# A change to a kernel

A Trainium2 kernel in raw Bass. Each change is traced through the code before it is run; then its result is given, and at the end why.

## The inputs

From the reference program:

~~~python
kernel_name = 'mk_sandwich_d1_jaxref_r8_6a6fe5'
~~~

The reference program's inputs, by name, type and shape:

~~~text
L0_attn_x: float32 [4, 512, 128]
L0_attn_w_qkv: float32 [384, 128]
L0_attn_w_out: float32 [128, 128]
L0_ffn_router_w: float32 [128, 8]
L0_ffn_w1: float32 [8, 128, 128]
L0_ffn_w2: float32 [8, 128, 128]
L0_ffn_shared_gate_up: float32 [128, 256]
L0_ffn_shared_down: float32 [128, 128]
L0_ffn_shared_gate_w: float32 [128, 1]
~~~

## The kernel

This version passes the check below. Parts that the changes do not touch are left out, as marked.

~~~python
import math
from contextlib import ExitStack
import concourse.bass as bass
from concourse import mybir
F32 = mybir.dt.float32
F32R = mybir.dt.float32r
U32 = mybir.dt.uint32
ACT = mybir.ActivationFunctionType
ALU = mybir.AluOpType
AX = mybir.AxisListType
P = 128
B, T, D = 4, 512, 128
NT = T // P
HT = NT // 2
TH = T // 2
H, HD = 16, 8
G = 4
HG = H // G
KEYS = 64
KB = NT * KEYS
KH = KB // 2
KBUF = 3
PARTS = 3
SNAKE = 23
E = 8
RC = E + 2
VW = 32
QSCALE = float(HD) ** -0.5
EPS = 1e-5
ADDED = 4
TANH = 4
MROW = 96
C_ID = 0
C_HM = C_ID + P
C_ONE = C_HM + HG
C_VM = C_ONE + G * HG
C_IO = C_VM + 2
C_GM = C_IO + E
C_END = C_GM + G
def hidden_bank(n):
    if n == E + 4:
        return 1
    return 4 + n % 2 if n < E + 2 else (2, 4, 3)[(n - E - 2) % 3]
def output_bank(m, tile=0):
    if m == (E + 1) * B - 1 and tile >= HT:
        return 0
    return (3, 0)[m % 2] if m < E + 1 else 5 + (m - E - 1) % 3
def scalar_k(b, k):
    return k in ((-1, 1, 3) if b == B - 1 else (-1, 1, 3, 5))
def weighted(m, tiles=NT):
    b, k = m // (E + 1), m % (E + 1) - 1
    mine = [(c, j) for c in range(B) for j in range(-1, E) if scalar_k(c, j) == scalar_k(b, k)]
    return "yb" if scalar_k(b, k) else "ya", NT * mine.index((b, k)) + tiles
def made(b, k):
    if b == 0:
        return ("sh0", k + 2) if k < TANH else ("sh", k - TANH + 1)
    return "sh", E - TANH + (E + 1) * (b - 1) + k + 2
def program(nc, x, w_qkvT, w_outT, router_w, w1, w2, gate_up, down, gate_w, xp, consts, out):
    with ExitStack() as ctx:
        def sb(name, shape, dt=F32):
            return ctx.enter_context(nc.sbuf_tensor(name, shape, dt))
        def sem(name):
            return ctx.enter_context(nc.semaphore(name))
        cst = sb("cst", [P, C_END])
        sel = sb("sel", [P, G, 4, 32], F32R)
        X = sb("X", [P, B, NT, D])
        XP = sb("XP", [P, B, NT, D])
        XN = sb("XN", [P, 2, NT, D])
# ... lines 69 to 84 left out
        Y = sb("Y", [P, NT, D])
        O = sb("O", [P, 2, NT, D])
        oT = sb("oT", [P, T])
        TR = XP
        X3 = sb("X3", [P, NT, D])
        XH = sb("XH", [P, B, T], F32R)
        XL = sb("XL", [P, B, T], F32R)
# ... lines 92 to 108 left out
        FO = XN
        LG = sb("LG", [P, B, NT, RC])
        DL = sb("DL", [P, B, NT, E + 1])
        EX = sb("EX", [P, B, NT, E + 1])
        EZ = sb("EZ", [P, B, NT])
        PB = sb("PB", [P, B, NT, E])
        M8 = sb("M8", [P, B, NT, 8])
        I8 = sb("I8", [P, B, NT, 8], U32)
        EQ = sb("EQ", [P, B, 2, NT, E])
        CW = sb("CW", [P, B, NT, E])
        nmx = sb("nmx", [P, B, 3, NT])
        SG = sb("SG", [P, B, NT])
        mh = sb("mh", [P, B, NT])
        ST = sb("ST", [P, 4, B, NT, 6])
        MV = sb("MV", [P, 4, B, NT, 2])
        VE = sb("VE", [P, 4, B, NT])
        RS = sb("RS", [P, 4, B, NT])
        NM = sb("NM", [P, 4, B, NT])
        nhalf = sb("nhalf", [P, NT])
        warm = sb("warm", [P, 1])
        base = sb("base", [P, NT, E + 1])
        ps = [ctx.enter_context(nc.psum_tensor(f"bank{i}", [P, 512], F32)) for i in range(8)]
        S1, S2 = ps[0:2], ps[2:4]
        PA, PBk = ps[4], ps[5]
        PC, PD = ps[6], ps[7]
        names = ("yz selz ld_cst ld_wqkv ld_wout ld_w1 ld_w2 ld_gu ld_dwn ld_rw "
                 "selr vzero vones mzero nhalf_set base_set "
                 "w1hs w1ls guhs guls rwhs rwls rwz rwsz "
                 "xn xT_ps xT qc xk qh ql kc kh kl v_ps vb ks_ps ks kb_d kf ksf "
                 "s1 mx mq mT_ps mev_a mev_d s2 ex pv avc at rd on oT_ps oTs y tr x3n x3T_ps x3h x3l rt lg "
                 "nx dl ez sm iv pb m8 i8 eq eqs cw sg "
                 "yc h th_s sh0 sh hp ys ya yb pa fa f1 f2 mh_s fo cen trm").split()
        S = {n: sem(n) for n in names}
        ld_x = [sem(f"ld_x{b}") for b in range(B)]
        ld_xp = [sem(f"ld_xp{b}") for b in range(B)]
        st, ag, ve, pw, nm = ([sem(f"{n}{k}") for k in range(4)] for n in ("st", "ag", "ve", "pw", "nm"))
        stored = [sem(f"stored{b}") for b in range(B)]
        ld_x0 = [sem(f"ld_x0_{h}") for h in range(2)]
        k_in = [sem(f"k_in{b}") for b in range(B)]
        q_in = [sem(f"q_in{b}") for b in range(B)]
        q_in0 = [sem(f"q_in0_{h}") for h in range(2)]
        ident = cst[:, C_ID:C_ID + P]
        x_v = x.rearrange("b (t p) d -> b p t d", p=P)
        xp_v = xp.rearrange("b (t p) d -> b p t d", p=P)
        out_v = out.rearrange("b (t p) d -> b p t d", p=P)
        def bank(t, n, w=P):
            return t[:, 0:n * w].rearrange("p (n w) -> p n w", n=n)
        def y_bank(b):
            return PA if b + 1 < B - 1 else S1[0]
        def x3_bank(b):
            return PA if b + 2 < B - 1 else S1[1]
        def s2_bank(n):
            return n % 2 if n < 8 * (B - 1) else 0
        def wait_made(engine, b, k):
            name, value = made(b, k)
            engine.wait_ge(S[name], value)
        def wait_weighted(engine, m):
            name, value = weighted(m)
            engine.wait_ge(S[name], value)
        block = ctx.enter_context(nc.Block())
        @block.sync
        def _(sp):
# ... lines 171 to 175 left out
            def q_place_0(h):
                for j in range(PARTS):
                    sp.wait_ge(S["ql" if j == 2 else "qh"], h + 1)
                    part = (qcl if j == 2 else qch)[:, TH * h:TH * (h + 1)]
                    sp.dma_start(Qs[32 * j:32 * j + 32, 0, :, TH * h:TH * (h + 1)].bitcast(F32),
                                 part.bitcast(F32)).then_inc(q_in0[h], 16)
            def q_place(b):
                if b >= 2:
                    sp.wait_ge(S["s2"], 8 * (b - 1))
                for j in range(PARTS):
                    sp.wait_ge(S["ql" if j == 2 else "qh"], b + 2)
                    sp.dma_start(Qs[32 * j:32 * j + 32, b % 2].bitcast(F32),
                                 (qcl if j == 2 else qch)[:].bitcast(F32)).then_inc(q_in[b], 16)
            def k_place(b, j):
                if b >= KBUF:
                    sp.wait_ge(S["s2"], 8 * (b - KBUF + 1))
                else:
                    sp.wait_ge(S["kf"], NT * b)
                sp.wait_ge(S["kl" if j == 1 else "kh"], b + 2)
                for h in range(HG):
                    sp.dma_start(Kb[32 * j + HD * h:32 * j + HD * (h + 1), b % KBUF, :, :, h].bitcast(F32),
                                 (kcl if j == 1 else kch)[32 * h:32 * (h + 1)].bitcast(F32)).then_inc(k_in[b], 16)
# ... lines 198 to 206 left out
            for j in (0, 2, 1):
                k_place(2, j)
            sp.dma_start(X[:, 0], x_v[0]).then_inc(ld_x[0], 16)
            q_place(2)
            for b in range(1, B):
                sp.dma_start(X[:, b], x_v[b]).then_inc(ld_x[b], 16)
            sp.dma_start(w2n[:], w2.rearrange("e f d -> f e d")).then_inc(S["ld_w2"], 16)
            sp.dma_start(dwn[:], down).then_inc(S["ld_dwn"], 16)
# ... lines 215 to 227 left out
        def _(pool):
            nc.gpsimd.memset(nhalf[:], -0.5).then_inc(S["nhalf_set"], 1)
            nc.gpsimd.memset(base[:, :, 0:E], math.e).then_inc(S["base_set"], 1)
            nc.gpsimd.memset(base[:, :, E:E + 1], 1 / math.e).then_inc(S["base_set"], 1)
            nc.gpsimd.memset(rwn[:, E + 1:RC], 0.0).then_inc(S["rwz"], 1)
            nc.gpsimd.memset(Vb[:], 0.0).then_inc(S["vzero"], 1)
            pool.wait_ge(S["vzero"], 1)
            for j in range(2):
                for u in range(2):
                    nc.gpsimd.memset(Vb[KEYS * j:KEYS * (j + 1), u, :, :, 2 * HD + j:2 * HD + j + 1],
                                     1.0).then_inc(S["vones"], 1)
            def w_low(lo, full, hi, hs_, n, signal):
                pool.wait_ge(hs_, n)
                nc.gpsimd.tensor_tensor(lo, full, hi.bitcast(F32), ALU.subtract).then_inc(signal, 1)
            def key_fill(u, s):
                nc.gpsimd.tensor_copy(Kb[:, u, :, s], cst[:, C_ONE:C_ONE + G * HG].rearrange(
                    "p (g h) -> p g h", g=G).unsqueeze(3).to_broadcast([P, G, HG, KEYS])).then_inc(S["kf"], 1)
            def key_columns(b):
                if b >= 1:
                    pool.wait_ge(S["v_ps"], b)
                pool.wait_ge(S["xT"], b + 2)
                nc.gpsimd.tensor_copy(
                    xk[:].rearrange("p s (two k) -> p s two k", two=2),
                    xT[:, 0:T:2].rearrange("p (s k) -> p s k", s=NT).unsqueeze(2)
                    .to_broadcast([P, NT, 2, KEYS])).then_inc(S["xk"], 1)
            def router_exp(b):
                pool.wait_ge(S["base_set"], 2)
                pool.wait_ge(S["dl"], 2 * (b + 1))
                nc.gpsimd.tensor_tensor(EX[:, b], base[:], DL[:, b], ALU.pow).then_inc(S["ez"], 2)
            def powers_0(h):
                t0, t1 = HT * h, HT * (h + 1)
                pool.wait_ge(ve[0], h + 1)
                if h == 0:
                    pool.wait_ge(S["nhalf_set"], 1)
                    pool.wait_ge(S["vones"], 4)
                nc.gpsimd.tensor_tensor(RS[:, 0, 0, t0:t1], VE[:, 0, 0, t0:t1], nhalf[:, t0:t1],
                                        ALU.pow).then_inc(pw[0], 1)
            def powers(k, b):
                pool.wait_ge(ve[k], b + 2 if k == 0 else b + 1)
                nc.gpsimd.tensor_tensor(RS[:, k, b], VE[:, k, b], nhalf[:], ALU.pow).then_inc(pw[k], 1)
            def router_low():
                w_low(rwl, rwn[:], rwh, S["rwhs"], 1, S["rwls"])
            def shared_low():
                w_low(gul[:], gun[:], guh[:], S["guhs"], 1, S["guls"])
            def experts_low():
                w_low(w1l[:], w1n[:], w1h[:], S["w1hs"], 1, S["w1ls"])
            def add_weighted(b):
                for j in (1, 2) if b < B - 1 else (1,):
                    pool.wait_ge(S["yb"], weighted((E + 1) * b + 2 * j + 2)[1])
                    if j == 2:
                        pool.wait_ge(S["pa"], 2 * b + 1)
                    nc.gpsimd.tensor_tensor(Tm[:, 0], Tm[:, 0], Tm[:, j], ALU.add).then_inc(S["pa"], 1)
            powers_0(0)
            powers_0(1)
            powers(0, 1)
            pool.wait_ge(S["ld_cst"], 16)
            for s in range(NT):
                key_fill(1, s)
            key_columns(0)
            key_columns(1)
            powers(0, 2)
            for s in range(NT):
                key_fill(2, s)
            router_low()
            shared_low()
            for i in range(B):
                if i >= 1:
                    powers(1, i - 1)
                if i + 2 < B:
                    key_columns(i + 2)
                if i == 0:
                    powers(0, 3)
                if i >= 1:
                    powers(2, i - 1)
                if i == B - 1:
                    add_weighted(0)
                if i == 1:
                    experts_low()
            router_exp(B - 2)
            for b in range(B - 1):
                powers(3, b)
                if b == 0:
                    powers(1, B - 1)
                    powers(2, B - 1)
                if b == 1:
                    router_exp(B - 1)
                add_weighted(b + 1)
            for h in range(2):
                pool.wait_ge(ve[3], B + h)
                nc.gpsimd.tensor_tensor(RS[:, 3, B - 1, HT * h:HT * (h + 1)], VE[:, 3, B - 1, HT * h:HT * (h + 1)],
                                        nhalf[:, 0:HT], ALU.pow).then_inc(pw[3], 1)
        @block.tensor
        def _(pe):
            mm, tp = nc.tensor.matmul, nc.tensor.transpose
            def warm_up(n, width, to=S1[0]):
                for _ in range(n):
                    mm(to[:, 0:width], Y[:, 0], Y[:].rearrange("p t d -> p (t d)")[:, 0:width], start=True, stop=True)
            def split3(out_, wh, wl, vh, vl):
                mm(out_, wh, vh, start=True, stop=False)
                mm(out_, wl, vh, start=False, stop=False)
                return mm(out_, wh, vl, start=False, stop=True)
            def x_T_0(h):
                if h == 0:
                    pe.wait_ge(S["ld_cst"], 16)
                for t in range(HT):
                    pe.wait_ge(S["xn"], HT * h + t + 1)
                    i = tp((PA, PBk)[h][:, t * P:(t + 1) * P], XN[:, 0, HT * h + t], ident)
                i.then_inc(S["xT_ps"], 1)
            def qkv_0(h):
                pe.wait_ge(S["xT"], h + 1)
                if h == 0:
                    pe.wait_ge(S["ld_wqkv"], 16)
                t0, t1 = TH * h, TH * (h + 1)
                mm((PD, S2[1])[h][:, 0:KH], wqkv_n[:, 1], xT[:, t0:t1:2], start=True, stop=True).then_inc(S["kc"], 1)
                mm((PC, S2[0])[h][:, 0:TH], wqkv_n[:, 0], xT[:, t0:t1], start=True, stop=True).then_inc(S["qc"], 1)
            def select_k_0(h):
                if h == 0:
                    pe.wait_ge(S["selr"], 1)
                pe.wait_ge(S["kh"], h + 1)
                pe.wait_ge(S["kl"], h + 1)
                for g in range(G):
                    o = (PA, PBk)[h][0:MROW, g * KH:(g + 1) * KH]
                    mm(o, sel[:, g, 0:3], kch[:, KH * h:KH * (h + 1)], start=True, stop=False)
                    i = mm(o, sel[:, g, 1:4], kcl[:, KH * h:KH * (h + 1)], start=False, stop=True)
                i.then_inc(S["ks_ps"], 1)
            def x_T(b):
                if b == 1:
                    pe.wait_ge(S["ks"], 1)
                else:
                    pe.wait_ge(S["kl"], b + 1)
                if b >= 3:
                    pe.wait_ge(S["yc"], b - 2)
                for t in range(NT):
                    pe.wait_ge(S["xn"], NT * b + t + 1)
                    i = tp(PA[:, t * P:(t + 1) * P], XN[:, b % 2, t], ident)
                i.then_inc(S["xT_ps"], 1)
            def q_project(b):
                pe.wait_ge(S["xT"], b + 2)
                pe.wait_ge(*((S["ks"], 2) if b == 1 else (S["vb"], 2 * b)))
                mm(PBk[:], wqkv_n[:, 0], xT[:], start=True, stop=True).then_inc(S["qc"], 1)
            def k_project(b):
                pe.wait_ge(S["xT"], b + 2)
                mm(PA[:, 0:KB], wqkv_n[:, 1], xT[:, 0:T:2], start=True, stop=True).then_inc(S["kc"], 1)
            def values(b):
                pe.wait_ge(*((S["ql"], b + 1) if b else (S["kl"], 1)))
                pe.wait_ge(S["xk"], b + 1)
                for s in range(NT):
                    i = mm((PBk if b else PD)[:, s * P:(s + 1) * P], xk[:, s], wqkv_n[:, 2], start=True, stop=True)
                i.then_inc(S["v_ps"], 1)
            def scores_q(b, s, halves=(0, 1)):
                for half in halves:
# ... lines 379 to 385 left out
                    if n >= 2:
                        pe.wait_ge(S["mx"], n - 1)
                    for j in range(2):
                        g = 2 * half + j
                        i = mm(S1[n % 2][:, j * 256:(j + 1) * 256], Qs[0:MROW, b % 2, g, s * P:(s + 1) * P],
                               Kb[0:MROW, b % KBUF, g, s], start=True, stop=True)
                    i.then_inc(S["s1"], 1)
            def max_T(b):
                pe.wait_ge(S["mq"], 2 * (b + 1))
                if b >= 1:
                    pe.wait_ge(S["avc"], NT * b)
                for s in range(NT):
                    i = tp(PC[:, s * P:(s + 1) * P], Mq[:, b % 2, s].bitcast(F32), ident)
                i.then_inc(S["mT_ps"], 1)
            def scores_k(b, s, halves=(0, 1)):
                for half in halves:
                    n = (b * NT + s) * 2 + half
                    pe.wait_ge(*((S["mev_d"], b + 1) if half else (S["mev_a"], 2 * b + 2)))
                    if s == 0 and half == 0:
                        if b == 0:
# ... lines 406 to 408 left out
                    if n >= 2:
                        pe.wait_ge(S["ex"], n if b == B - 1 else n - 1)
                    for j in range(4):
                        g, pr = 2 * half + j // 2, j % 2
                        i = mm(S2[s2_bank(n)][:, j * P:(j + 1) * P],
                               Kb[:, b % KBUF, g, s, 2 * pr:2 * pr + 2],
                               Qs[:, b % 2, g, s * P:(s + 1) * P], start=True, stop=True)
                    i.then_inc(S["s2"], 1)
            def attend(b, s):
                if s == 0:
                    pe.wait_ge(S["mev_a"], 2 * b + 2)
                if NT * b + s >= 1:
                    pe.wait_ge(S["avc"], NT * b + s)
                pe.wait_ge(S["vb"], 2 * (b + 1))
                pe.wait_ge(S["vones"], 4)
                for half in range(2):
                    n = (b * NT + s) * 2 + half
                    pe.wait_ge(S["ex"], n + 1)
                    for j in range(4):
                        i = mm(PC[j * VW:(j + 1) * VW, (s % 2) * 2 * P + half * P:(s % 2) * 2 * P + (half + 1) * P],
                               Vb[:, b % 2, s, half * 4 + j], Pr[:, n % 4, j], start=True, stop=True)
                i.then_inc(S["pv"], 1)
            def attend_T(b, s):
                pe.wait_ge(S["avc"], NT * b + s + 1)
                if s == 0:
                    pe.wait_ge(*((S["oTs"], b) if b else (S["vb"], 2)))
                if s == 2:
                    pe.wait_ge(S["on"], 2 * b + 1)
                for half in range(2):
                    c = (s % 2) * 2 * P + half * P
                    i = tp(PD[:, c:c + P], AVs[:, s % 2, half * P:(half + 1) * P], ident)
                i.then_inc(S["at"], 1)
            def output_T(b):
                pe.wait_ge(S["on"], 2 * (b + 1))
                for s in range(NT):
                    i = tp(PD[:, s * P:(s + 1) * P], O[:, b % 2, s], ident)
                i.then_inc(S["oT_ps"], 1)
# ... lines 446 to 458 left out
            def moe_in(b):
                pe.wait_ge(S["x3n"], NT * (b + 1))
                if b < B - 3:
                    pe.wait_ge(S["yc"], b + 2)
                else:
                    pe.wait_ge(S["mx"], 8 * B)
                if b == B - 1:
                    wait_made(pe, 1, 0)
                for s in range(NT):
                    i = tp(x3_bank(b)[:, s * P:(s + 1) * P], X3[:, s], ident)
                i.then_inc(S["x3T_ps"], 1)
            def router(b):
                pe.wait_ge(S["x3h"], b + 1)
                pe.wait_ge(S["x3l"], b + 1)
                pe.wait_ge(S["rwhs"], 1)
                pe.wait_ge(S["rwls"], 1)
                pe.wait_ge(S["rwsz"], 1)
                for s in range(NT):
                    xh, xl = XH[:, b, s * P:(s + 1) * P], XL[:, b, s * P:(s + 1) * P]
                    o = x3_bank(b)[:, s * 2 * RC:(s + 1) * 2 * RC]
                    mm(o, xh, rws[:, 0:2], start=True, stop=False)
                    i = mm(o, xl, rws[:, 1:3], start=False, stop=True)
                i.then_inc(S["rt"], 1)
# ... lines 482 to 581 left out
            def gate(b):
                if b == 0:
                    pe.wait_ge(S["guhs"], 1)
                    pe.wait_ge(S["guls"], 1)
                hidden((E + 2) * b, guh[:, 0], gul[:, 0], b)
            def up(b):
                hidden((E + 2) * b + 1, guh[:, 1], gul[:, 1], b)
            def expert_h(b, e):
                if b == 0 and e == 0:
                    pe.wait_ge(S["w1hs"], 1)
                    pe.wait_ge(S["w1ls"], 1)
                hidden((E + 2) * b + 2 + e, w1h[:, e], w1l[:, e], b)
            def shared_o(b):
                pe.wait_ge(S["hp"], b + 1)
                if b == 0:
                    pe.wait_ge(S["ld_dwn"], 16)
                outputs((E + 1) * b, (hs0 if b == 0 else hs)[:, 3], dwn[:])
            def expert_o(b, e):
                wait_made(pe, b, e)
                if b == 0 and e == 0:
                    pe.wait_ge(S["ld_w2"], 16)
                outputs((E + 1) * b + 1 + e, (hs0 if b == 0 else hs)[:, e % 3], w2n[:, e])
# ... lines 604 to 666 left out
        def _(act):
            A = nc.scalar.activation
            act.dma_start(XP[:, 0, 0:HT], xp_v[0][:, 0:HT]).then_inc(ld_x0[0], 16)
            act.dma_start(cst[:], consts).then_inc(S["ld_cst"], 16)
            def normalise_x_0(h):
                act.wait_ge(nm[0], h + 1)
                act.wait_ge(ld_x0[h], 16)
                for t in range(HT * h, HT * (h + 1)):
                    A(XN[:, 0, t], XP[:, 0, t], ACT.Identity, scale=RS[:, 0, 0, t:t + 1],
                      bias=NM[:, 0, 0, t:t + 1]).then_inc(S["xn"], 1)
            def x_copy_0(h):
                act.wait_ge(S["xT_ps"], h + 1)
                A(xT[:, TH * h:TH * (h + 1)], (PA, PBk)[h][:, 0:TH], ACT.Copy).then_inc(S["xT"], 1)
            def k_high_0(h):
                act.wait_ge(S["kc"], h + 1)
                A(kch[:, KH * h:KH * (h + 1)], (PD, S2[1])[h][:, 0:KH], ACT.Copy).then_inc(S["kh"], 1)
            def q_high_0(h):
                act.wait_ge(S["qc"], h + 1)
                A(qch[:, TH * h:TH * (h + 1)], (PC, S2[0])[h][:, 0:TH], ACT.Copy, scale=QSCALE).then_inc(S["qh"], 1)
            def k_rows_0(h):
                act.wait_ge(S["ks_ps"], h + 1)
                A(Ks[0:MROW, :, KH * h:KH * (h + 1)], (PA, PBk)[h][0:MROW, :].rearrange("p (g n) -> p g n", g=G),
                  ACT.Copy).then_inc(S["ks"], 1)
            def normalise_x(b, tiles=range(NT)):
                act.wait_ge(nm[0], b + 2)
                act.wait_ge(ld_xp[b], 16)
                if b >= 2:
                    act.wait_ge(S["xT_ps"], b)
                for t in tiles:
                    A(XN[:, b % 2, t], XP[:, b, t], ACT.Identity, scale=RS[:, 0, b, t:t + 1],
                      bias=NM[:, 0, b, t:t + 1]).then_inc(S["xn"], 1)
            def x_copy(b):
                act.wait_ge(S["xT_ps"], b + 2)
                act.wait_ge(*((S["qc"], 2) if b == 1 else (S["kc"], b + 1)))
                act.wait_ge(S["xk"], b)
                A(xT[:], PA[:], ACT.Copy).then_inc(S["xT"], 1)
            def max_rows(b, groups=(0, 1)):
                act.wait_ge(S["mT_ps"], b + 1)
                if b >= 2:
                    act.wait_ge(S["s2"], 8 * (b - 1))
                for g in groups:
                    A(Qs[MROW:P, b % 2, g], PC[MROW:P, 0:T], ACT.Copy).then_inc(S["mev_a"], 1)
            def q_place_1():
                for j in range(PARTS):
                    act.wait_ge(S["ql" if j == 2 else "qh"], 3)
                    act.dma_start(Qs[32 * j:32 * j + 32, 1].bitcast(F32),
                                  (qcl if j == 2 else qch)[:].bitcast(F32)).then_inc(q_in[1], 16)
            def q_high(b):
                act.wait_ge(S["qc"], b + 2)
                for done in q_in0 if b == 1 else (q_in[b - 1],):
                    act.wait_ge(done, 16 * PARTS)
                A(qch[:], PBk[:], ACT.Copy, scale=QSCALE).then_inc(S["qh"], 1)
            def k_high(b):
                act.wait_ge(S["kc"], b + 2)
                if b == 1:
                    act.wait_ge(S["ks_ps"], 2)
                else:
                    act.wait_ge(k_in[b - 1], 16 * PARTS * HG)
                A(kch[:], PA[:, 0:KB], ACT.Copy).then_inc(S["kh"], 1)
            def o_copy(b):
                act.wait_ge(S["oT_ps"], b + 1)
                if b >= 1:
                    act.wait_ge(S["y"], b)
                A(oT[:], PD[:], ACT.Copy).then_inc(S["oTs"], 1)
            def y_copy(b):
                act.wait_ge(S["y"], b + 1)
                if b >= 1:
                    act.wait_ge(S["tr"], NT * b)
                A(Y[:], bank(y_bank(b), NT), ACT.Copy).then_inc(S["yc"], 1)
            def v_blocks(b):
                act.wait_ge(S["v_ps"], b + 1)
                if b == 0:
                    act.wait_ge(S["vones"], 4)
                if b >= 2:
                    act.wait_ge(S["pv"], NT * (b - 1))
                v = (PBk if b else PD)[:].rearrange("p (j two c) -> p j two c", two=2, c=HD)
                o = Vb[:, b % 2].rearrange("p s j c -> p (s j) c")
                for j in range(2):
                    A(o[:, :, j * HD:(j + 1) * HD], v[:, :, j], ACT.Copy,
                      scale=cst[:, C_VM + j:C_VM + j + 1]).then_inc(S["vb"], 1)
            def attended(b, s):
                n = NT * b + s
                act.wait_ge(S["pv"], n + 1)
                if n >= 2:
                    act.wait_ge(S["at"], n - 1)
                A(AVs[:, s % 2], PC[:, (s % 2) * 2 * P:(s % 2 + 1) * 2 * P], ACT.Copy).then_inc(S["avc"], 1)
            def exps(b, s, halves=(0, 1)):
                for half in halves:
                    n = (b * NT + s) * 2 + half
                    act.wait_ge(S["s2"], n + 1)
                    if n >= 4:
                        act.wait_ge(S["pv"], (n - 4) // 2 + 1)
                    A(Pr[:, n % 4], bank(S2[s2_bank(n)], 4), ACT.Exp).then_inc(S["ex"], 1)
            def normalise_3(b, tiles=range(NT)):
                act.wait_ge(nm[2], b + 1)
                if b >= 1:
                    act.wait_ge(S["x3T_ps"], b)
                for t in tiles:
                    A(X3[:, t], TR[:, b, t], ACT.Identity, scale=RS[:, 2, b, t:t + 1],
                      bias=NM[:, 2, b, t:t + 1]).then_inc(S["x3n"], 1)
            def x3_high(b):
                act.wait_ge(S["x3T_ps"], b + 1)
                A(XH[:, b], x3_bank(b)[:], ACT.Copy).then_inc(S["x3h"], 1)
            def key_rows_fill():
                A(Ks[MROW:P], cst[MROW:P, C_GM:C_GM + G].unsqueeze(2).to_broadcast([P - MROW, G, KB]),
                  ACT.Copy).then_inc(S["ksf"], 1)
            def router_high():
                act.wait_ge(S["ld_rw"], 32)
                act.wait_ge(S["rwz"], 1)
                A(rwh, rwn[:], ACT.Copy).then_inc(S["rwhs"], 1)
            def shared_high():
                act.wait_ge(S["ld_gu"], 16)
                A(guh[:], gun[:], ACT.Copy).then_inc(S["guhs"], 1)
            def experts_high():
                act.wait_ge(S["ld_w1"], 16)
                A(w1h[:], w1n[:], ACT.Copy).then_inc(S["w1hs"], 1)
            def router_exp(b):
                act.wait_ge(S["dl"], 2 * (b + 1))
                A(EX[:, b, :, 0:E], DL[:, b, :, 0:E], ACT.Exp).then_inc(S["ez"], 1)
                A(EX[:, b, :, E:E + 1], DL[:, b, :, E:E + 1], ACT.Exp, scale=-1.0).then_inc(S["ez"], 1)
# ... lines 787 to 844 left out
            def tanh(k):
                n, m = (0, 0) if k < 0 else (k + 2, k + 1)
                act.wait_ge(S["h"], n + 1)
                if m == 0:
                    act.wait_ge(S["s2"], 8 * (B - 1))
                if m >= 2:
                    act.wait_ge(S["sh0"], m - 1)
                A(th[:, m % 2], ps[hidden_bank(n)][:], ACT.Tanh, scale=0.5).then_inc(S["th_s"], 1)
# ... lines 853 to 881 left out
            def last_shift():
                b = B - 1
                act.wait_ge(ve[2], B)
                for t in range(NT):
                    A(TR[:, b, t], TR[:, b, t], ACT.Identity, bias=NM[:, 1, b, t:t + 1]).then_inc(S["trm"], 1)
            def finish_out(b, t0=0, t1=NT):
                act.wait_ge(S["mh_s"], 2 * (b + 1) + (2 if t0 else 0))
                if b >= 2:
                    act.wait_ge(stored[b - 2], 16)
                for t in range(t0, t1):
                    act.wait_ge(S["f1"], NT * b + t + 1)
                    A(FO[:, b % 2, t], acc[:, b, t], ACT.Identity, bias=mh[:, b, t:t + 1]).then_inc(S["f2"], 1)
# ... lines 894 to 945 left out
        def _(dve):
            V = nc.vector
            def spread(k, b, tiles, t0=0, t1=NT):
                for t in range(t0, t1):
                    V.bn_stats(ST[:, k, b, t], tiles[t]).then_inc(st[k], 1)
            def gather(k, b, t0=0, t1=NT):
                for t in range(t0, t1):
                    dve.wait_ge(st[k], NT * b + t + 1)
                    V.bn_aggr(MV[:, k, b, t], ST[:, k, b, t]).then_inc(ag[k], 1)
                dve.wait_ge(ag[k], NT * b + t1)
                V.tensor_scalar(VE[:, k, b, t0:t1], MV[:, k, b, t0:t1, 1], EPS, None, ALU.add).then_inc(ve[k], 1)
            def stats(k, b, tiles, t0=0, t1=NT):
                spread(k, b, tiles, t0, t1)
                gather(k, b, t0, t1)
            def neg_mean_0(h):
                t0, t1 = HT * h, HT * (h + 1)
                dve.wait_ge(pw[0], h + 1)
                V.scalar_tensor_tensor(out=NM[:, 0, 0, t0:t1], in0=MV[:, 0, 0, t0:t1, 0], scalar=-1.0,
                                       in1=RS[:, 0, 0, t0:t1], op0=ALU.mult, op1=ALU.mult).then_inc(nm[0], 1)
            def k_low_0(h):
                n0, n1 = KH * h, KH * (h + 1)
                dve.wait_ge(S["kh"], h + 1)
                V.tensor_tensor(kcl[:, n0:n1], (PD, S2[1])[h][:, 0:KH], kch[:, n0:n1].bitcast(F32),
                                ALU.subtract).then_inc(S["kl"], 1)
            def q_low_0(h):
                t0, t1 = TH * h, TH * (h + 1)
                dve.wait_ge(S["qh"], h + 1)
                V.scalar_tensor_tensor(out=qcl[:, t0:t1], in0=(PC, S2[0])[h][:, 0:TH], scalar=QSCALE,
                                       in1=qch[:, t0:t1].bitcast(F32),
                                       op0=ALU.mult, op1=ALU.subtract).then_inc(S["ql"], 1)
            def k_blocks_0(h, heads):
                dve.wait_ge(S["ks"], h + 1)
                dve.wait_ge(S["ksf"], 1)
                for j in heads:
                    V.tensor_scalar(Kb[:, 0, :, HT * h:HT * (h + 1), j],
                                    Ks[:, :, KH * h:KH * (h + 1)].bitcast(F32)
                                    .rearrange("p g (s k) -> p g s k", k=KEYS),
                                    cst[:, C_HM + j:C_HM + j + 1], None, ALU.mult).then_inc(S["kb_d"], 1)
            def neg_mean(k, b):
                dve.wait_ge(pw[k], b + 2 if k == 0 else b + 1)
                V.scalar_tensor_tensor(out=NM[:, k, b], in0=MV[:, k, b, :, 0], scalar=-1.0, in1=RS[:, k, b],
                                       op0=ALU.mult, op1=ALU.mult).then_inc(nm[k], 1)
            def stats_0(h):
                dve.wait_ge(ld_x0[h], 16)
                stats(0, 0, [XP[:, 0, t] for t in range(NT)], HT * h, HT * (h + 1))
            def spread_x(b):
                dve.wait_ge(ld_xp[b], 16)
                spread(0, b, [XP[:, b, t] for t in range(NT)])
            def q_low(b):
                dve.wait_ge(S["qh"], b + 2)
                for done in q_in0 if b == 1 else (q_in[b - 1],):
                    dve.wait_ge(done, 16 * PARTS)
                V.scalar_tensor_tensor(out=qcl[:], in0=PBk[:], scalar=QSCALE, in1=qch[:].bitcast(F32),
                                       op0=ALU.mult, op1=ALU.subtract).then_inc(S["ql"], 1)
            def k_low(b):
                dve.wait_ge(S["kh"], b + 2)
                if b == 1:
                    dve.wait_ge(S["ks_ps"], 2)
                else:
                    dve.wait_ge(k_in[b - 1], 16 * PARTS * HG)
                V.tensor_tensor(kcl[:], PA[:, 0:KB], kch[:].bitcast(F32), ALU.subtract).then_inc(S["kl"], 1)
            def max_rows(b):
                dve.wait_ge(S["mev_a"], 2 * b + 1)
                if b >= 2:
                    dve.wait_ge(S["s2"], 8 * (b - 1))
                V.tensor_copy(Qs[MROW:P, b % 2, 2:4], Qs[MROW:P, b % 2, 0:1].bitcast(F32)
                              .to_broadcast([P - MROW, 2, T])).then_inc(S["mev_d"], 1)
            def maxima(b, s, halves=(0, 1)):
                for half in halves:
                    n = (b * NT + s) * 2 + half
                    dve.wait_ge(S["s1"], n + 1)
                    V.tensor_reduce(negm[:, b % 2, s, 8 * half:8 * half + 8], bank(S1[n % 2], 8, KEYS), AX.X,
                                    ALU.max, negate=True).then_inc(S["mx"], 1)
            def max_split(b):
                dve.wait_ge(S["mx"], 8 * (b + 1))
                if b == 0:
                    dve.wait_ge(S["mzero"], 1)
                V.tensor_copy(Mq[:, b % 2, :, MROW:MROW + H], negm[:, b % 2]).then_inc(S["mq"], 1)
                dve.wait_ge(S["mq"], 2 * b + 1)
                V.tensor_tensor(Mq[:, b % 2, :, MROW + H:P], negm[:, b % 2],
                                Mq[:, b % 2, :, MROW:MROW + H].bitcast(F32), ALU.subtract).then_inc(S["mq"], 1)
            def divide(b, c):
                dve.wait_ge(S["at"], NT * b + 2 * c + 2)
                o = PD[:].rearrange("p (j w) -> p j w", w=VW)
                V.reciprocal(rden[:, b % 2, c], o[:, :, 2 * HD:2 * HD + 2]).then_inc(S["rd"], 1)
                dve.wait_ge(S["rd"], 2 * b + c + 1)
                V.tensor_tensor(O[:, b % 2, 2 * c:2 * c + 2].rearrange("p s (j two d) -> p (s j) two d", two=2, d=HD),
                                o[:, :, 0:2 * HD].rearrange("p j (two d) -> p j two d", two=2),
                                rden[:, b % 2, c].unsqueeze(3).to_broadcast([P, H, 2, HD]),
                                ALU.mult).then_inc(S["on"], 1)
            def spread_y(b):
                dve.wait_ge(S["yc"], b + 1)
                spread(1, b, [Y[:, t] for t in range(NT)])
            def add_rows(b):
                dve.wait_ge(nm[1], b + 1)
                dve.wait_ge(S["xn"], NT * (b + 1))
                dve.wait_ge(ld_x[b], 16)
                for t in range(NT):
                    V.scalar_tensor_tensor(out=TR[:, b, t], in0=Y[:, t], scalar=RS[:, 1, b, t:t + 1],
                                           in1=X[:, b, t], op0=ALU.mult, op1=ALU.add).then_inc(S["tr"], 1)
            def spread_r(b):
                dve.wait_ge(S["tr"], NT * (b + 1))
                spread(2, b, [TR[:, b, t] for t in range(NT)])
            def x3_low(b):
                dve.wait_ge(S["x3h"], b + 1)
                V.tensor_tensor(XL[:, b], x3_bank(b)[:], XH[:, b].bitcast(F32), ALU.subtract).then_inc(S["x3l"], 1)
            def logits(b):
                dve.wait_ge(S["rt"], b + 1)
                V.tensor_reduce(LG[:, b], x3_bank(b)[:, 0:NT * 2 * RC].rearrange("p (t two c) -> p t c two", t=NT, two=2),
                                AX.X, ALU.add).then_inc(S["lg"], 1)
            def largest_logit(b):
                dve.wait_ge(S["lg"], b + 1)
                V.tensor_reduce(nmx[:, b, 0], LG[:, b, :, 0:E], AX.X, ALU.max, negate=True).then_inc(S["nx"], 1)
            def below_largest(b):
                dve.wait_ge(S["nx"], b + 1)
                V.tensor_tensor(DL[:, b, :, 0:E], LG[:, b, :, 0:E], nmx[:, b, 0].unsqueeze(2).to_broadcast([P, NT, E]),
                                ALU.add).then_inc(S["dl"], 1)
                V.tensor_copy(DL[:, b, :, E:E + 1], LG[:, b, :, E:E + 1]).then_inc(S["dl"], 1)
            def wide(a):
                return a.unsqueeze(2).to_broadcast([P, NT, E])
            def router_sums(b):
                dve.wait_ge(S["ez"], 2 * (b + 1))
                V.tensor_scalar(EZ[:, b], EX[:, b, :, E], 1.0, None, ALU.add).then_inc(S["sm"], 1)
                V.tensor_reduce(nmx[:, b, 1], EX[:, b, :, 0:E], AX.X, ALU.add).then_inc(S["sm"], 1)
            def router_inverse(b):
                dve.wait_ge(S["sm"], 2 * (b + 1))
                V.reciprocal(SG[:, b], EZ[:, b]).then_inc(S["sg"], 1)
                V.reciprocal(nmx[:, b, 2], nmx[:, b, 1]).then_inc(S["iv"], 1)
            def probabilities(b):
                dve.wait_ge(S["iv"], b + 1)
                V.tensor_tensor(PB[:, b], EX[:, b, :, 0:E], wide(nmx[:, b, 2]), ALU.mult).then_inc(S["pb"], 1)
            def largest_two(b):
                dve.wait_ge(S["pb"], b + 1)
                for t in range(NT):
                    V.max(M8[:, b, t], PB[:, b, t]).then_inc(S["m8"], 1)
            def their_experts(b):
                for t in range(NT):
                    dve.wait_ge(S["m8"], NT * b + t + 1)
                    V.max_index(I8[:, b, t], M8[:, b, t], PB[:, b, t]).then_inc(S["i8"], 1)
            def chosen(b):
                dve.wait_ge(S["i8"], NT * (b + 1))
                iota = cst[:, C_IO:C_IO + E].unsqueeze(1).to_broadcast([P, NT, E])
                for j in range(2):
                    V.tensor_tensor(EQ[:, b, j], iota, wide(I8[:, b, :, j]), ALU.is_equal).then_inc(S["eq"], 1)
            def combine(b):
                dve.wait_ge(S["eq"], 2 * (b + 1))
                V.tensor_tensor(EQ[:, b, 0], EQ[:, b, 0], EQ[:, b, 1], ALU.add).then_inc(S["eqs"], 1)
            def expert_weights(b):
                dve.wait_ge(S["eqs"], b + 1)
                half = TANH if b == 0 else 0
                for e0, e1, c in ((0, half, 0.5), (half, E, 1.0)):
                    if e1 > e0:
                        V.scalar_tensor_tensor(out=CW[:, b, :, e0:e1], in0=EQ[:, b, 0, :, e0:e1], scalar=c,
                                               in1=PB[:, b, :, e0:e1], op0=ALU.mult, op1=ALU.mult).then_inc(S["cw"], 1)
            V.memset(Y[:], 0.0).then_inc(S["yz"], 1)
            V.memset(sel[:].bitcast(F32), 0.0).then_inc(S["selz"], 1)
# ... lines 1102 to 1122 left out
            k_low(1)
            maxima(0, 3)
            max_split(0)
            for i in range(B - 1):
                p1 = i + 2 < B
                max_rows(i)
                maxima(i + 1, 0)
                if i == 0:
                    spread_x(2)
                    gather(0, 2)
                maxima(i + 1, 1)
                if i == 0:
                    neg_mean(0, 2)
                if i >= 1:
                    spread_y(i - 1)
                    gather(1, i - 1)
                if i >= 2:
                    x3_low(i - 2)
                maxima(i + 1, 2)
                if i >= 1:
                    neg_mean(1, i - 1)
                    add_rows(i - 1)
                    spread_r(i - 1)
                    gather(2, i - 1)
                if p1:
                    q_low(i + 2)
                    k_low(i + 2)
                if i == 0:
                    spread_x(3)
                    gather(0, 3)
                divide(i, 0)
                if i == 0:
                    neg_mean(0, 3)
                if i >= 2:
                    logits(i - 2)
                    largest_logit(i - 2)
                    below_largest(i - 2)
                if i >= 1:
                    neg_mean(2, i - 1)
                maxima(i + 1, 3)
                max_split(i + 1)
                divide(i, 1)
            def accumulate(b, k):
                n = (E + 1) * b + k + 1
                dve.wait_ge(S["ys"], n + 1)
                if k == 0:
                    dve.wait_ge(S["cw"], b + 2)
                if b == B - 1 and k == ADDED + 1:
                    dve.wait_ge(S["fa"], B)
                before = max(j for j in range(-1, k) if j < 0 or not scalar_k(b, j))
                for t in range(NT):
                    name, value = weighted(n - k + before, t + 1)
                    dve.wait_ge(S[name], value)
                    V.scalar_tensor_tensor(out=acc[:, b, t], in0=ps[output_bank(n)][:, t * P:(t + 1) * P],
                                           scalar=CW[:, b, t, k:k + 1], in1=acc[:, b, t],
                                           op0=ALU.mult, op1=ALU.add).then_inc(S["ya"], 1)
            def add_other(b):
                dve.wait_ge(S["pa"], 2 * (b + 1) - (b == B - 1))
                dve.wait_ge(S["ya"], weighted((E + 1) * b + (ADDED if b == B - 1 else E - 1) + 1)[1])
                V.tensor_tensor(acc[:, b], acc[:, b], Tm[:, 0], ALU.add).then_inc(S["fa"], 1)
            def norm_out(b):
                dve.wait_ge(S["ya"], weighted((E + 1) * b + E)[1])
                dve.wait_ge(S["fa"], b + 1)
                stats(3, b, [acc[:, b, t] for t in range(NT)])
            def last_expert():
                b, k, n = B - 1, E - 1, (E + 1) * B - 1
                dve.wait_ge(S["ya"], weighted(n - 1)[1])
                for h in range(2):
                    dve.wait_ge(S["ys"], n + 1 + h)
                    for t in range(HT * h, HT * (h + 1)):
                        V.scalar_tensor_tensor(out=acc[:, b, t], in0=ps[output_bank(n, t)][:, t * P:(t + 1) * P],
                                               scalar=CW[:, b, t, k:k + 1], in1=acc[:, b, t],
                                               op0=ALU.mult, op1=ALU.add).then_inc(S["ya"], 1)
                    dve.wait_ge(S["ya"], weighted(n, HT * (h + 1))[1])
                    stats(3, b, [acc[:, b, t] for t in range(NT)], HT * h, HT * (h + 1))
# ... lines 1198 to 1201 left out
            def last_out(h):
                b = B - 1
                dve.wait_ge(pw[3], B + h)
                if h == 0:
                    dve.wait_ge(S["trm"], NT)
                    dve.wait_ge(stored[b - 2], 16)
                for t in range(HT * h, HT * (h + 1)):
                    dve.wait_ge(S["cen"], t + 1)
                    V.scalar_tensor_tensor(out=FO[:, b % 2, t], in0=acc[:, b, t], scalar=RS[:, 3, b, t:t + 1],
                                           in1=TR[:, b, t], op0=ALU.mult, op1=ALU.add).then_inc(S["fo"], 1)
            def finish(b, t0=0, t1=NT):
                done = 2 * b + (2 if t0 else 0)
                dve.wait_ge(pw[3], b + (2 if t0 else 1))
                V.tensor_tensor(mh[:, b, t0:t1], MV[:, 3, b, t0:t1, 0], RS[:, 3, b, t0:t1],
                                ALU.mult).then_inc(S["mh_s"], 1)
                for t in range(t0, t1):
                    V.scalar_tensor_tensor(out=acc[:, b, t], in0=acc[:, b, t], scalar=RS[:, 3, b, t:t + 1],
                                           in1=TR[:, b, t], op0=ALU.mult, op1=ALU.add).then_inc(S["f1"], 1)
                    if t == t0:
                        dve.wait_ge(S["mh_s"], done + 1)
                        V.tensor_tensor(mh[:, b, t0:t1], NM[:, 1, b, t0:t1], mh[:, b, t0:t1],
                                        ALU.subtract).then_inc(S["mh_s"], 1)
            def silu_0(k):
                n, m = (0, 0) if k < 0 else (k + 2, k + 1)
                dve.wait_ge(S["th_s"], m + 1)
                if k >= 3:
                    dve.wait_ge(S["ys"], k - 1)
                V.scalar_tensor_tensor(out=hs0[:, k % 3 if k >= 0 else 3], in0=th[:, m % 2], scalar=1.0,
                                       in1=ps[hidden_bank(n)][:], op0=ALU.add, op1=ALU.mult).then_inc(S["sh0"], 1)
            def gated(b):
                n = (E + 2) * b + 1
                dve.wait_ge(S["h"], n + 1)
                wait_made(dve, b, -1)
                h_ = (hs0 if b == 0 else hs)[:, 3]
                V.scalar_tensor_tensor(out=h_, in0=h_, scalar=0.5 if b == 0 else 1.0, in1=ps[hidden_bank(n)][:],
                                       op0=ALU.mult, op1=ALU.mult).then_inc(S["hp"], 1)
            i = B - 1
            max_rows(i)
            silu_0(-1)
            x3_low(i - 2)
            gated(0)
            router_sums(i - 3)
            router_inverse(i - 3)
            probabilities(i - 3)
            largest_two(i - 3)
            their_experts(i - 3)
            chosen(i - 3)
            combine(i - 3)
            expert_weights(i - 3)
            spread_y(i - 1)
            gather(1, i - 1)
            silu_0(0)
            neg_mean(1, i - 1)
            add_rows(i - 1)
            spread_r(i - 1)
            gather(2, i - 1)
            silu_0(1)
            logits(i - 2)
            largest_logit(i - 2)
            below_largest(i - 2)
            accumulate(0, 0)
            silu_0(2)
            neg_mean(2, i - 1)
            divide(i, 0)
            silu_0(3)
            accumulate(0, 2)
            divide(i, 1)
            router_sums(i - 2)
            router_inverse(i - 2)
            probabilities(i - 2)
            largest_two(i - 2)
            their_experts(i - 2)
            chosen(i - 2)
            combine(i - 2)
            expert_weights(i - 2)
            accumulate(0, 4)
            x3_low(i - 1)
            logits(i - 1)
            largest_logit(i - 1)
            below_largest(i - 1)
            accumulate(0, 6)
            gated(1)
            accumulate(0, 7)
            add_other(0)
            norm_out(0)
            spread_y(B - 1)
            gather(1, B - 1)
            for b in range(1, B):
                accumulate(b, 0)
                if b == 1:
                    neg_mean(1, B - 1)
                    add_rows(B - 1)
                    spread_r(B - 1)
                    gather(2, B - 1)
                accumulate(b, 2)
                if b == 1:
                    neg_mean(2, B - 1)
                    router_sums(B - 2)
                    router_inverse(B - 2)
                    probabilities(B - 2)
                    largest_two(B - 2)
                    their_experts(B - 2)
                    chosen(B - 2)
                    combine(B - 2)
                    expert_weights(B - 2)
                if b == B - 1:
                    finish(b - 1)
                accumulate(b, 4)
                if b < B - 1:
                    finish(b - 1)
                else:
                    add_other(b)
                    accumulate(b, 5)
# ... lines 1315 to 1358 left out
def snake_order():
    import numpy as np
    rows = -(-T // SNAKE)
    grid = np.arange(rows * SNAKE).reshape(rows, SNAKE)
    grid[1::2] = grid[1::2, ::-1]
    flat = grid.reshape(-1)
    return flat[flat < T]
_INS = ["L0_attn_x", "L0_attn_w_qkv", "L0_attn_w_out", "L0_ffn_router_w", "L0_ffn_w1", "L0_ffn_w2",
        "L0_ffn_shared_gate_up", "L0_ffn_shared_down", "L0_ffn_shared_gate_w"]
def kernel(**inputs):
# ... lines 1369 to 1380 left out
    for n, a in named:
        arrays[f"in_{n}"] = a
        args.append(nc.dram_tensor(f"in_{n}", a.shape, mybir.dt.from_np(a.dtype), kind="ExternalInput").ap())
    out = nc.dram_tensor("out", (B, T, D), F32, kind="ExternalOutput").ap()
# ... lines 1385 to 1388 left out
~~~

## The check

Each version is built for the chip and then run in the instruction-level simulator with its race detector on. The run must end, and the outputs must be finite and agree with the reference within bounds. A version can fail by a data race, a semaphore race, a deadlock, NaN or inf, wrong values, a read of memory that it has not written, or a refusal by the build. The simulator fills memory that was never written with NaN and refuses most reads of bytes that still belong to an earlier tile. The race detector takes semaphore waits and drains, with what follows from them, as order. Queue order serves between TensorE's matmuls and transposes, except in the row-tile case below; on another engine it does not order a compute instruction's write after an earlier compute instruction's read, whatever the distance. It also counts as data races, when nothing orders them, two engines on one PSUM bank and 32-partition quadrant, reads included; two matmuls from different row tiles of one tiling mode into one bank and quadrant; and two Pool instructions in which different Q7 cores both read or both write the same 16 partitions, the cores being counted from each operand's start partition. A wait on an engine's compute instruction covers its earlier compute instructions. Most reads of SBUF or PSUM bytes last written under another tensor's name are refused, padding included.

## Change 1, to the kernel above

~~~diff
--- before.py
+++ after.py
@@ -254,6 +254,13 @@
                 pool.wait_ge(S["base_set"], 2)
                 pool.wait_ge(S["dl"], 2 * (b + 1))
                 nc.gpsimd.tensor_tensor(EX[:, b], base[:], DL[:, b], ALU.pow).then_inc(S["ez"], 2)
+            def add_rows(b):
+                pool.wait_ge(nm[1], b + 1)
+                pool.wait_ge(S["xn"], NT * (b + 1))
+                pool.wait_ge(ld_x[b], 16)
+                for t in range(NT):
+                    nc.gpsimd.scalar_tensor_tensor(out=TR[:, b, t], in0=Y[:, t], scalar=RS[:, 1, b, t:t + 1],
+                                           in1=X[:, b, t], op0=ALU.mult, op1=ALU.add).then_inc(S["tr"], 1)
             def powers_0(h):
                 t0, t1 = HT * h, HT * (h + 1)
                 pool.wait_ge(ve[0], h + 1)
@@ -293,6 +300,7 @@
             for i in range(B):
                 if i >= 1:
                     powers(1, i - 1)
+                    add_rows(i - 1)
                 if i + 2 < B:
                     key_columns(i + 2)
                 if i == 0:
@@ -308,6 +316,7 @@
                 powers(3, b)
                 if b == 0:
                     powers(1, B - 1)
+                    add_rows(B - 1)
                     powers(2, B - 1)
                 if b == 1:
                     router_exp(B - 1)
@@ -1036,13 +1045,6 @@
             def spread_y(b):
                 dve.wait_ge(S["yc"], b + 1)
                 spread(1, b, [Y[:, t] for t in range(NT)])
-            def add_rows(b):
-                dve.wait_ge(nm[1], b + 1)
-                dve.wait_ge(S["xn"], NT * (b + 1))
-                dve.wait_ge(ld_x[b], 16)
-                for t in range(NT):
-                    V.scalar_tensor_tensor(out=TR[:, b, t], in0=Y[:, t], scalar=RS[:, 1, b, t:t + 1],
-                                           in1=X[:, b, t], op0=ALU.mult, op1=ALU.add).then_inc(S["tr"], 1)
             def spread_r(b):
                 dve.wait_ge(S["tr"], NT * (b + 1))
                 spread(2, b, [TR[:, b, t] for t in range(NT)])
@@ -1141,7 +1143,6 @@
                 maxima(i + 1, 2)
                 if i >= 1:
                     neg_mean(1, i - 1)
-                    add_rows(i - 1)
                     spread_r(i - 1)
                     gather(2, i - 1)
                 if p1:
@@ -1252,7 +1253,6 @@
             gather(1, i - 1)
             silu_0(0)
             neg_mean(1, i - 1)
-            add_rows(i - 1)
             spread_r(i - 1)
             gather(2, i - 1)
             silu_0(1)
@@ -1290,7 +1290,6 @@
                 accumulate(b, 0)
                 if b == 1:
                     neg_mean(1, B - 1)
-                    add_rows(B - 1)
                     spread_r(B - 1)
                     gather(2, B - 1)
                 accumulate(b, 2)
~~~

### Trace

1. The hunks in order.
 - Pool gains a function `add_rows(b)`: waits on `nm[1]`, `xn`, `ld_x[b]`; reads `Y`, `RS[:, 1, b]`, `X[:, b]`; writes `TR[:, b]`; increments `tr`.
 - The Pool loop calls `add_rows(i - 1)` after `powers(1, i - 1)`, for i = 1, 2, 3.
 - The Pool tail calls `add_rows(B - 1)` between `powers(1, B - 1)` and `powers(2, B - 1)`.
 - The DVE definition goes, and with it its three waits.
 - Three DVE calls go: in the main loop, after `neg_mean(1, i - 1)` in the tail, and at b = 1.

2. Operands. `Y`, `RS`, `X` and `TR` (that is, `XP`) are all `sb` tensors in F32, so Pool's lack of a PSUM port does not matter. Each operand starts at partition 0 and spans 128, so Q7 core k touches its own 16 partitions in every operand. The scalar is a `[P, 1]` fp32 slice. Whether the builder takes `scalar_tensor_tensor` on Pool is not shown: the Trainium skill's GPSIMD page treats elementwise work there as slower rather than forbidden, but names only `tensor_tensor`, `memset`, `tensor_copy` and the like. Printed Pool code uses only those three, even for a constant exponent (`nhalf`). This stays a residual risk.

3. Inputs for b = 0. Is `Y` complete when Pool reads it? `neg_mean(1, 0)` increments `nm[1]` to 1 on DVE, behind `spread_y(0)`, which waited `yc` ≥ 1. Pool's `pool.wait_ge(nm[1], b + 1)` therefore follows ACT's `y_copy(0)`. `RS[:, 1, 0]` was written by Pool itself. DVE waited `pw[1]` ≥ 1 before `nm[1]`, so that completion is covered without trusting Pool queue order. `X` is covered by `ld_x[0]` ≥ 16.

4. Overwriting `XP` through `TR`. ACT's reads in `normalise_x` are counted by `xn`: 4 for b = 0, 8 for b = 1, 16 for b = 3, matching `NT * (b + 1)`. DVE's `bn_stats` reads of `XP[:, b]` precede `nm[1]` on the same engine, and a wait on an engine's compute instruction covers its earlier compute instructions. Both closed.

5. Reuse of `Y`. `y_copy(b)` waits `tr` ≥ `NT * b`. For b = 1 that is 4, Pool's four increments for b = 0. Does this still cover DVE's `spread_y(0)` reads? Pool waited `nm[1]` ≥ 1, later than those reads on DVE, so yes.

6. Readers of `TR`. `spread_r(b)` still waits `tr` ≥ `NT * (b + 1)`: 4, 8, 12, 16. `normalise_3` waits `nm[2]`, which follows it. `finish` reads `TR` later on DVE. `last_shift` waits `ve[2]` ≥ 4, which follows the DVE reads and thereby Pool's writes.

7. Waits lost on DVE. `finish` reads `NM[:, 1, b]`, formerly behind DVE's own `nm[1]` wait. Now `spread_r` waits `tr`, whose Pool producer waited `nm[1]`, `xn` and `ld_x`. All three facts come back to DVE transitively, and `spread_r` is the next DVE call at each of the three sites, so no DVE instruction slips through a gap.

8. Could `tr` be met by mixed increments? All three DVE calls and the definition are gone; Pool alone increments, in batch order b = 0, 1, 2, 3. No mixture is visible.

9. Pool blocking at i = 1. The order is `powers(1, 0)`, `add_rows(0)`, `key_columns(3)`, `powers(2, 0)`. Only `key_columns(3)` is newly delayed behind DVE's `neg_mean(1, 0)`. Before that, DVE needs `maxima(2, 0..2)` and `yc` ≥ 1. Can batch 2 scores need `xk` = 4? Only `values(3)` does. It writes `PBk` after `q_project(3)`, which needs `vb` ≥ 6, and `PBk` must be drained by `q_low(3)` first. `q_low(3)` already stands after `neg_mean(1, 0)` on DVE. The PE call order is left out, but this dependence places `values(3)` beyond the point; no cycle appears.

10. Blocking at i = 2 and 3. After `add_rows(1)` and `add_rows(2)` comes `powers(2, i - 1)`, which already needed `ve[2]`, hence the row sums. Nothing unrelated is newly delayed.

11. Tail at b = 0. `add_rows(3)` needs `nm[1]` = 4, from DVE after `accumulate(1, 0)`. The next Pool call, `powers(2, 3)`, needed `ve[2]` = 4 from later still. `add_weighted(0)` and `router_exp(2)` are already behind. No cycle.

12. Weighing. Arithmetic and operands are unchanged, and the order closes throughout. The riskiest new access is Pool's write of `TR` over `XP`, closed by `pool.wait_ge(S["xn"], NT * (b + 1))` together with `nm[1]`. The forecast is a pass, the remaining doubt being a build refusal of this instruction on Pool.

Verdict before the run: it passes the check (chance of passing: 54 in 100).

### Result

The version was refused by the build.

~~~text
ValueError: I-212: Engine Pool is invalid for TensorScalarPtr instruction. Must be DVE. A scalar_tensor_tensor runs only on the Vector engine (DVE), and the compiler refuses the program. Use nc.vector.scalar_tensor_tensor
  line 1384, in kernel: program(nc, *args, out)
  line 227, in program: @block.gpsimd
  line 303, in _: add_rows(i - 1)
  line 262, in add_rows: nc.gpsimd.scalar_tensor_tensor(out=TR[:, b, t], in0=Y[:, t], scalar=RS[:, 1, b, t:t + 1],
~~~

## Trying a fix

Step 2 left this risk open: I-212 refuses `nc.gpsimd.scalar_tensor_tensor` (line 262, reached from `add_rows(i - 1)`, line 303) because it is DVE-only. Pool must use `tensor_tensor`: a product, then a sum ordered behind it by a new semaphore, with `tr` still raised `NT` times per batch.

~~~diff
--- before.py
+++ after.py
@@ -138,5 +138,5 @@
                  "s1 mx mq mT_ps mev_a mev_d s2 ex pv avc at rd on oT_ps oTs y tr x3n x3T_ps x3h x3l rt lg "
                  "nx dl ez sm iv pb m8 i8 eq eqs cw sg "
-                 "yc h th_s sh0 sh hp ys ya yb pa fa f1 f2 mh_s fo cen trm").split()
+                 "yc h th_s sh0 sh hp ys ya yb pa fa f1 f2 mh_s fo cen trm trs").split()
         S = {n: sem(n) for n in names}
         ld_x = [sem(f"ld_x{b}") for b in range(B)]
@@ -259,7 +259,9 @@
                 pool.wait_ge(S["xn"], NT * (b + 1))
                 pool.wait_ge(ld_x[b], 16)
+                nc.gpsimd.tensor_tensor(TR[:, b], Y[:], RS[:, 1, b].unsqueeze(2).to_broadcast([P, NT, D]),
+                                        ALU.mult).then_inc(S["trs"], 1)
+                pool.wait_ge(S["trs"], b + 1)
                 for t in range(NT):
-                    nc.gpsimd.scalar_tensor_tensor(out=TR[:, b, t], in0=Y[:, t], scalar=RS[:, 1, b, t:t + 1],
-                                           in1=X[:, b, t], op0=ALU.mult, op1=ALU.add).then_inc(S["tr"], 1)
+                    nc.gpsimd.tensor_tensor(TR[:, b, t], TR[:, b, t], X[:, b, t], ALU.add).then_inc(S["tr"], 1)
             def powers_0(h):
                 t0, t1 = HT * h, HT * (h + 1)
~~~

Pool already runs `tensor_tensor`, and the `trs` wait orders the sums behind the product; `tr` still reaches 4, 8, 12 and 16, each covering the reads of `Y`. New risks are the broadcast operand on Pool, one more semaphore, and a cycle or a race in a left-out order that the refusal hid, chiefly around the delayed `key_columns(3)`. Separate fp32 operations should stay within bounds. A pass is more likely than not. Chance of passing: 80 in 100.

The patched version passed the check.

The pass confirms that the build takes the two `tensor_tensor` calls, the product with a broadcast operand, and that the moved waits close; the patched version was not run on a chip. The patch cures the fault and keeps the row sums on Pool. It gives up the fused form: five Pool instructions per batch instead of four, and a `trs` wait between product and sums. No other printed Pool call needs mending. The left-out orders named in the forecast raised no fault.

## Why change 1 failed

The rule that decides the case is the builder's: a `scalar_tensor_tensor` is taken only on DVE. It comes from the message. The refusal came while the program was being emitted, before any semaphore or data order was tested. Before the change the same arithmetic stood in the DVE block under `V = nc.vector`, which protected these lines. In the patched version `TR` holds the product for a while, so the sums need a wait on it.

The trace in hindsight. Step 2 raised the deciding question and did not settle it. It noted "Whether the builder takes `scalar_tensor_tensor` on Pool is not shown" and saw that printed Pool code uses only `tensor_tensor`, `memset` and `tensor_copy`, then left it as "a residual risk"; step 12 forecast a pass over it, and that forecast was wrong. Every `scalar_tensor_tensor` printed in the kernel before the change is on `nc.vector`. Pool's powers are all `tensor_tensor`, even with the constant exponent tensor `nhalf`. That pattern pointed at a limit, though it did not prove one.

Step 12's "the order closes throughout" was never tested on the failing version, which produced no program. The patched version's pass supports the moved waits in steps 3 to 11, but for one product and four sums per batch, not four fused instructions. Step 9 holds in that only `key_columns(3)` is newly delayed at i = 1: `powers(2, 0)` and `experts_low()` also stand behind the row sums, but `powers(2, 0)` already waited for `ve[2]`, which follows them, and `experts_low()` comes after it.

To carry over. When an instruction moves to another engine, check that the builder accepts that exact instruction there before tracing semaphores. `scalar_tensor_tensor` runs only on DVE; on Pool the same arithmetic took a `tensor_tensor` product and `tensor_tensor` sums with a semaphore wait between them.
